# A change to a kernel

A Trainium2 kernel in raw Bass for eight cores. Each change is traced through the code before it is run; then its result is given, and at the end why.

## The inputs

From the reference program:

~~~python
kernel_name = 'mk_adaln_d1_jaxref_r8_4d2b70'
~~~

The reference program's inputs, by name, type and shape, before any split over the cores:

~~~text
L0_attn_x: float32 [8, 512, 128]
L0_attn_Wqkv: float32 [384, 128]
L0_attn_Wg: float32 [16, 128]
L0_attn_bg: float32 [16]
L0_attn_Wb: float32 [16, 128]
L0_attn_bb: float32 [16]
L0_attn_Wout: float32 [128, 128]
L0_ffn_norm1_w: float32 [128]
L0_ffn_norm2_w: float32 [128]
L0_ffn_wq: float32 [128, 128]
L0_ffn_wk: float32 [128, 128]
L0_ffn_wv: float32 [128, 128]
L0_ffn_wo: float32 [128, 128]
L0_ffn_router_w: float32 [128, 8]
L0_ffn_sh_gate: float32 [128, 256]
L0_ffn_sh_up: float32 [128, 256]
L0_ffn_sh_down: float32 [256, 128]
L0_ffn_e_gate: float32 [8, 128, 256]
L0_ffn_e_up: float32 [8, 128, 256]
L0_ffn_e_down: float32 [8, 256, 128]
L0_c: float32 [8, 128]
L0_wmod: float32 [128, 768]
~~~

## The kernel

This version passes the check below. Parts that the changes do not touch are left out, as marked.

~~~python
from contextlib import ExitStack
import concourse.bass as bass
from concourse import mybir
F32 = mybir.dt.float32
BF16 = mybir.dt.bfloat16
F32R = mybir.dt.float32r
ALU = mybir.AluOpType
ACT = mybir.ActivationFunctionType
AX = mybir.AxisListType.X
AXY = mybir.AxisListType.XY
P = 128
def adaln_block(nc, x, c, wmod, w_in, w_out, biases, w_attn, w_rout, norms, w_experts, out):
    T, D = x.shape
    H = (w_in.shape[1] - 3 * D) // 2
    DH = D // H
    NT = T // P
    E = w_rout.shape[1]
    FF = w_experts.shape[2] // 3
    NF = FF // P
    NE = E + 1
    LN_EPS, RMS_EPS, L2_EPS = 1e-5, 1e-6, 1e-12
    SCALE = float(DH) ** -0.5
    assert D == P and NT * P == T
    NSEG = P // H
    L = T // NSEG
    C = DH
    N = L // C
    R = 2 * DH
    HALF = N // 2
    PAIRED = 3
    PAIRED0 = 2
    WARM_START = 10
    WARM_H = 4
    WARM_TRANSFERS = 7
    WARM_SCORES = 1
    WARM_NORM = 4
    RHS_AT = 2
    NO = 4
    QPART = (0, 0, 0, 1, 1, 2)
    KPART = (0, 1, 2, 0, 1, 0)
    ROWS = DH * len(QPART)
    MROWS = 3
    NP = H // 2
    HT, TPH = T // 2, NT // 2
    NU = 2 * TPH
    PLACED = 2
    GP = 3
    GC = DH + 1
    NM = NE * NF
    LAG = 10
    NA = 8
    NGU = 4
    FIRST_WEIGHED = (3, 5)
    WPARTS = 2
    rows_dram = nc.dram_tensor("score_rows", [2, NP - PLACED, 2, DH, len(QPART), T], BF16, kind="Internal").ap()
    comb_dram = nc.dram_tensor("combine_rows", [2, TPH * E, P], F32, kind="Internal").ap()
    top = ExitStack()
    with top:
        def sem(name):
            return top.enter_context(nc.semaphore(name))
        def sb(name, shape, dt=F32, stack=top):
            return stack.enter_context(nc.sbuf_tensor(name, shape, dt))
        psum = top.enter_context(nc.psum_tensor("psum", [P, 8, 512], F32))
        def bank(i):
            return psum[:, i, :]
# ... lines 66 to 83 left out
        ones_rows = sb("ones_rows", [P, 1])
        v_ext = sb("v_ext", [P, NT, H, 32])
# ... lines 86 to 160 left out
        with ExitStack() as gdn:
            def gb(name, shape, dt=F32):
                return sb(name, shape, dt, gdn)
            c_col = gb("c_col", [P, 1])
# ... lines 165 to 172 left out
            PPS = sum(N * (C - j) * R for j in range(C))
# ... lines 174 to 201 left out
            TB = C * HALF * R * DH
# ... lines 203 to 207 left out
            SS, SD = (NSEG - 1) * DH * DH, (NSEG - 1) * D
# ... lines 209 to 211 left out
            sbd = tb1[:, 2 * SS + SD:2 * SS + 2 * SD].rearrange("p (s c) -> p s c", c=D)
            assert L * R + 2 * NSEG * D + T <= TB and 2 * SS + 2 * SD <= TB
            py = gb("py", [P, N, C, R])
            tr = gb("tr", [P, N, DH, DH])
            sprod = gb("sprod", [P, N, R, DH, DH + 1])
            sh = gb("sh", [P, N + 1, R, DH])
            rep = gb("rep", [P, NSEG, H, DH])
            head_mask = gb("head_mask", [P, H])
            row_mask = gb("row_mask", [P, DH])
            cprod = gb("cprod", [P, NSEG - 1, DH, DH + 1])
            start = gb("start", [P, NSEG, DH])
        ffn = top.enter_context(ExitStack())
        def fb(name, shape, dt=F32):
            return sb(name, shape, dt, ffn)
        qs = fb("qs", [P, NP, T], BF16)
        ks = fb("ks", [P, 2, NP, T], BF16)
        w_hi = fb("w_hi", [P, NE, 3 * FF], F32R)
        w_lo = fb("w_lo", [P, NE, 3 * FF], F32R)
        w_raw = fb("w_raw", [P, 2, 3 * FF])
        t512 = fb("t512", [P, NT, D])
        xf = fb("xf", [P, NT, D])
        xr = fb("xr", [P, NT, D])
        sums = fb("sums", [P, NT])
        rstd_f = fb("rstd_f", [P, NT])
        hTf = fb("hTf", [P, T])
        parts = fb("parts", [P, 2, 3, T], BF16)
        rest = fb("rest", [P, 2, T])
        negm = fb("negm", [P, 2, TPH, 2])
        mrest = fb("mrest", [P, 2, 2, TPH, 2])
        NX = 4
        mrows = fb("mrows", [P, 2, HT], BF16)
        ex = fb("ex", [P, NX, 2, 2 * HT])
        cb_first = fb("cb_first", [P, E, TPH, P])
        after = ex[:, :, :, :].rearrange("p b k t -> p (b k t)")
        SL = max(NGU * HT, 2 * 2 * HT)
        sl = after[:, 0:NGU * HT].rearrange("p (b t) -> p b t", t=HT)
        cb = (cb_first, after[:, SL:SL + E * HT].rearrange("p (e t n) -> p e t n", e=E, n=P))
        hid = ks[:, :, :, :].rearrange("p g j t -> p (g j t)").bitcast(F32).rearrange("p (b t) -> p b t", t=HT)
        NH = hid.shape[1]
        ct = fb("ct", [P, 2, HT])
        rc = fb("rc", [P, TPH, 2 * GP])
        ctx = fb("ctx", [P, NT, D])
        ctxT = fb("ctxT", [P, T])
        x3 = fb("x3", [P, NT, D])
        h2T = fb("h2T", [P, T])
        rt = fb("rt", [P, 5, TPH, E])
        r1 = fb("r1", [P, 8, TPH])
        comb = fb("comb", [P, TPH, E])
        combT = fb("combT", [TPH * E, P])
        h2_hi = fb("h2_hi", [P, T], F32R)
        h2_lo = fb("h2_lo", [P, T], F32R)
        act_hi = fb("act_hi", [P, NA, HT], F32R)
        act_lo = fb("act_lo", [P, NA, HT], F32R)
        dT = fb("dT", [P, T])
        s_ao = sem("attention1_out")
# ... lines 267 to 283 left out
        s_p3 = [sem(f"{name}_third_part") for name in "qk"]
        s_k0 = sem("first_keys_out_dve")
        s_v = sem("v_out")
        s_ring = sem("ring_units")
        s_rows_set = sem("score_rows_initialised")
        s_stored = [sem(f"{name}_parts_stored") for name in "qk"]
        s_spread = [sem(f"{name}_rows_loaded") for name in "qk"]
        s_rel_act = sem("ring_released_act")
        s_rel_dve = sem("ring_released_dve")
        s_beside = sem("maxima_beside_q")
# ... lines 294 to 327 left out
        NWA, NWF = 3, 3
        turns = [(h, p) for h in range(2) for p in range(NP)]
        NW = len(turns)
# ... lines 331 to 337 left out
        TAIL = (("context_rows", 1, 3), ("output_projection", 6, 4), ("residual", 6, 4), ("rms", 7, 6),
# ... lines 339 to 343 left out
        LAST_SLOT = max(at for _, at, _ in TAIL)
        FIRST_TAIL = (NP + 2) * NU + 4
        def tail_at(h, slot):
            return [(kind, h, 0) for kind, *at in TAIL if at[h] == slot]
# ... lines 348 to 371 left out
        def expert_steps():
# ... lines 373 to 378 left out
            for u in range(2 * NM + LAG):
# ... lines 380 to 398 left out
                if u - LAG == NM + 9:
                    steps.append(("block_out", 0, 0))
            return steps + [("down_out", 1, 0), ("block_out", 1, 0)]
        order = [("place_q", 0, 0), ("place_k", 0, 0)]
        for w in range(NW + 2):
            order += attention_window(w)
        left = [step for e in range(NE) for step in [("weights_high", e, 0)] + [("weights_low", e, i) for i in range(WPARTS)] if step not in order]
        order += left
        order += expert_steps()
        readers = {"place_q": (s_rel_act, "place_q"), "place_k": (s_rel_act, "place_k"), "maxima": (s_rel_act, "maxima"),
                   "scores": (s_rel_dve, "scores"), "context": (s_rel_dve, "context"),
                   "context_rows": (s_rel_act, "context_rows"), "output_projection": (s_rel_dve, "residual"),
                   "h2_rows": (s_rel_act, "h2_rows"), "logits": (s_rel_dve, "best_logit"),
                   "combine_rows": (s_rel_dve, "combine_out"), "block_out": (s_rel_dve, "block_out")}
        second_down = ("down", NM, 0)
        ring = [u for u in order if u[0] in readers or u == second_down]
        place_of = {u: i for i, u in enumerate(ring)}
        def released(u):
            reader, kind = readers[u[0]]
            until = order.index((kind, u[1], u[2])) + 1
            kinds = [k for r, k in readers.values() if r is reader]
            return reader, sum(1 + (s[0] == "place_k" and s[1] > 0) for s in order[:until] if s[0] in kinds)
        def ring_bank(u):
            return bank(place_of[u] % 3)
        def tiles(h):
            return range(h * TPH, (h + 1) * TPH)
        def half_of(h):
            return slice(h * HT, (h + 1) * HT)
        block = top.enter_context(nc.Block())
        @block.sync
        def _(sp):
            sp.dma_start(x_tok[:, :, :], x.rearrange("(t p) d -> p t d", p=P)).then_inc(s_x, 16)
            sp.dma_start(w_in_sb[:, :], w_in).then_inc(s_w, 16)
            sp.dma_start(bias_sb[:, :], biases).then_inc(s_w, 16)
            sp.dma_start(w_out_sb[:, :], w_out).then_inc(s_w, 16)
            sp.dma_start(w_attn_sb[:, :, :], w_attn).then_inc(s_wf, 16)
            sp.dma_start(w_rout_sb[:, :], w_rout).then_inc(s_wf, 16)
            sp.dma_start(norm_w[:, :], norms).then_inc(s_wf, 16)
            sp.wait_ge(s_oT, 1)
            for e in range(2):
                sp.dma_start(w_raw[:, e, :], w_experts[:, e, :]).then_inc(s_we[e], 16)
            def store(i, first, n, part, broadcast, ready, value):
                sp.wait_ge(ready, value)
                src = parts[PLACED * 2 * DH:P, i, part:part + 1, :] if broadcast else parts[PLACED * 2 * DH:P, i, part:part + n, :]
                if broadcast and n > 1:
                    src = src.broadcast_to([P - PLACED * 2 * DH, n, T])
                dst = rows_dram[i].rearrange("p g d r t -> (p g d) r t")
                sp.dma_start(dst[:, first:first + n, :], src).then_inc(s_stored[i], 16)
            store(0, 0, 3, 0, True, s_p1, 1)
            store(1, 5, 1, 0, True, s_p1, 2)
            store(0, 3, 2, 1, True, s_p2, 1)
            store(1, 3, 2, 0, False, s_p2, 2)
            store(0, 5, 1, 2, True, s_p3[0], 1)
            store(1, 0, 3, 0, False, s_p3[1], 1)
            sp.wait_ge(s_rows_set, 1)
            for i in range(2):
                sp.wait_ge(s_stored[i], 16 * 3)
                for g in range(2):
                    dst = (ks[:, g] if i else qs)[64 * g:64 * g + ROWS, PLACED:NP, :]
                    sp.dma_start(dst, rows_dram[i, :, g].rearrange("p d r t -> (d r) p t")).then_inc(s_spread[i], 16)
            for e in range(2, NE):
                sp.wait_ge(s_wlo, WPARTS * (e - 1))
                sp.dma_start(w_raw[:, e % 2, :], w_experts[:, e, :]).then_inc(s_we[e % 2], 16)
            for h in range(2):
                sp.wait_ge(s_cmT, h + 1)
                sp.dma_start(comb_dram[h], combT[:, :]).then_inc(s_cst, 16)
                sp.wait_ge(s_cst, 16 * (h + 1))
                if h:
                    sp.wait_ge(s_pv, 2 * NW)
                spread = comb_dram[h].rearrange("(t e) n -> e t n", e=E)
                per = E // 4
                for e in range(E):
                    sp.dma_start(cb[h][:, e], spread[e].partition_broadcast(P)).then_inc(s_cld[h][e // per], 16)
            for tt in range(NT):
                sp.wait_ge(s_fin, tt + 1)
                sp.dma_start(out[tt * P:(tt + 1) * P, :], x_tok[:, tt, :]).then_inc(s_st, 16)
            sp.wait_ge(s_st, 16 * NT)
            sp.wait_ge(s_cst, 32)
        @block.gpsimd
        def _(pool):
            done = [0]
            def link(ins):
                done[0] += 1
                ins.then_inc(s_pch, 1)
                pool.wait_ge(s_pch, done[0])
# ... lines 484 to 494 left out
            def root(s_from, value, src, small, dst, s_to):
                n = dst.shape[1]
                pool.wait_ge(s_from, value)
                link(pool.tensor_tensor(above[:, 0:n], src, eps_wide[:, small, 0:n], ALU.add))
                pool.tensor_tensor(dst, above[:, 0:n], minus_half[:, 0:n], ALU.pow).then_inc(s_to, 1)
            root(s_var, NT, mv[:, :, 1], 0, rstd[:, :], s_rstd)
# ... lines 501 to 534 left out
            link(pool.memset(place[:, :, :, :, :], 0.0))
            heads = ident[:, 0:PLACED * 2 * DH].rearrange("p (j g d) -> p j g d", g=2, d=DH)
            for i, plan in enumerate((QPART, KPART)):
                for r, part in enumerate(plan):
                    dst = place[:, i, part].rearrange("p j (g c) -> p j g c", g=2)[:, :, :, r:ROWS:len(QPART)]
                    pool.tensor_copy(dst, heads).then_inc(s_place, 1)
            pool.wait_ge(s_wz, 1)
# ... lines 542 to 544 left out
            for i in range(PAIRED):
                pool.wait_ge(s_tb, C + 2 * i + 2)
                pool.tensor_tensor(tb[:, 1, 2 * i], tb[:, 1, 2 * i], tb[:, 1, 2 * i + 1], ALU.add).then_inc(s_tb_pairs, 1)
            link(pool.memset(v_ext[:, :, :, :], 0.0))
            for j in range(GP):
                pool.memset(v_ext[:, :, :, :].rearrange("p t (j g) c -> p t j g c", g=2)[:, :, j:NP:GP, :, GC * j + DH], 1.0).then_inc(s_place, 1)
            pool.memset(mpad[:, :, :, :], 0.0).then_inc(s_place, 1)
            pool.wait_ge(s_place, 1 + GP + 2 * len(QPART))
            for n in range(1, N - 1):
                pool.wait_ge(s_py, 1 + n // HALF)
                pool.wait_ge(s_state, n)
                if n > NO:
                    pool.wait_ge(s_ops_step, n - NO)
                pool.tensor_tensor(oprod[:, n % NO], py[:, n, :, DH:R].unsqueeze(2).broadcast_to([P, C, R, DH]),
                                   sh[:, n].unsqueeze(1).broadcast_to([P, C, R, DH]), ALU.mult).then_inc(s_op, 1)
            pool.wait_ge(s_pps, 2)
            link(pool.memset(qs[:, PLACED:NP, :], 0.0))
            for g in range(2):
                own, other = slice(64 * g, 64 * (g + 1)), slice(64 * (1 - g), 64 * (2 - g))
                link(pool.memset(ks[own, g, PLACED:NP, :], 1.0))
                link(pool.memset(ks[other, g, :, :], 0.0))
            pool.sem_inc(s_rows_set, 1)
            root(s_var2, NT, mv[:, :, 1], 0, rstd[:, :], s_rstd2)
            root(s_rms, NT, sums[:, :], 1, rstd_f[:, :], s_rmss)
            def split_maxima(w):
                pool.wait_ge(*released(("scores", w, NU - 1)))
                if w >= 2:
                    pool.wait_ge(s_ring, place_of[("maxima", w - 2, 0)] + 1)
                hi, mid, lo = (mpad[:, w % 2].rearrange("p t (g c) -> p t g c", g=2)[:, :, :, ROWS + i] for i in range(MROWS))
                m, a, b = negm[:, w % 2], mrest[:, w % 2, 0], mrest[:, w % 2, 1]
                link(pool.tensor_copy(hi, m))
                link(pool.tensor_tensor(a, m, hi, ALU.subtract))
                link(pool.tensor_copy(mid, a))
                pool.tensor_tensor(lo, a, mid, ALU.subtract).then_inc(s_mpart, 1)
            def maxima_beside(w):
                h, p = turns[w]
                pool.wait_ge(*released(("maxima", w, 0)))
                if p >= PLACED:
                    pool.wait_ge(s_spread[0], 32)
                pool.tensor_tensor(qs[:, p, half_of(h)], mrows[:, w % 2, :], qs[:, p, half_of(h)], ALU.add).then_inc(s_beside, 1)
            def weights_low(e, i):
                pool.wait_ge(s_whi, e + 1)
                piece = slice(i * 3 * FF // WPARTS, (i + 1) * 3 * FF // WPARTS)
                pool.tensor_tensor(w_lo[:, e, piece], w_raw[:, e % 2, piece], w_hi[:, e, piece], ALU.subtract).then_inc(s_wlo, 1)
            def hidden_low(u):
                pool.wait_ge(s_ahi, u + 1)
                pool.tensor_tensor(act_lo[:, u % NA, :], hid[:, u % NH, :], act_hi[:, u % NA, :], ALU.subtract).then_inc(s_alo, 1)
            for kind, a, b in order:
                if kind == "split":
                    split_maxima(a)
# ... lines 595 to 598 left out
                elif kind == "rms_root":
                    mine = slice(a * TPH, (a + 1) * TPH)
                    root(s_rms2, (a + 1) * TPH, sums[:, mine], 1, rstd_f[:, mine], s_rms2s)
                elif kind == "difference_exp" and a == 1:
                    pool.wait_ge(s_dd, 2)
                    pool.tensor_tensor(r1[:, 5, :], e_base[:, 0:TPH], r1[:, 4, :], ALU.pow).then_inc(s_de, 1)
                elif kind == "block_residual":
                    mine = slice(a * TPH, (a + 1) * TPH)
                    pool.wait_ge(s_x3, (a + 1) * TPH)
                    link(pool.tensor_tensor(t512[:, mine, :], x3[:, mine, :], rows[:, 3, :].unsqueeze(1).broadcast_to([P, TPH, D]), ALU.mult))
                    pool.tensor_tensor(x_tok[:, mine, :], x_tok[:, mine, :], t512[:, mine, :], ALU.add).then_inc(s_y0, 1)
                elif kind == "hidden":
                    hidden_low(a)
        @block.scalar
        def _(act):
# ... lines 614 to 621 left out
            act.wait_ge(s_xnT, 1)
            act.activation(hT[:, :], bank(2), ACT.Identity, scale=scale_shift[:, 1:2], bias=scale_shift[:, 0:1]).then_inc(s_hT, 1)
            for g in (0, 2):
                act.wait_ge(s_proj, g + 1)
# ... lines 626 to 635 left out
            for i in range(2):
                act.activation(gl[:, i, :], bank(2)[:, i * L:(i + 1) * L], ACT.Sigmoid, bias=bias_sb[:, i:i + 1]).then_inc(s_gates_out, 1)
            act.wait_ge(s_ss, 1)
            act.activation(ss[:, :, :], ss[:, :, :], ACT.Sqrt).then_inc(s_norm, 1)
# ... lines 640 to 642 left out
            for f in range(2):
# ... lines 644 to 648 left out
                lo = 1 - f
                act.activation(tr[:, at + lo:at + HALF], src[:, lo:, DH:R, :], ACT.Copy).then_inc(s_tbo, 1)
                act.activation(sprod[:, at + lo:at + HALF, 0:DH, :, DH], src[:, lo:, 0:DH, :], ACT.Copy).then_inc(s_tbo, 1)
                act.wait_ge(s_pps, f + 1)
                act.activation(py[:, at:at + HALF].rearrange("p n i r -> p (n i r)"), bank(2 + f), ACT.Copy).then_inc(s_py, 1)
            act.wait_ge(s_ops_step, HALF - 1)
            act.activation(o16[:, 0:L // 2, :].rearrange("p t r -> p (t r)"), bank(4), ACT.Copy).then_inc(s_o16, 1)
# ... lines 656 to 660 left out
            def by_token_out(turn, g):
                act.wait_ge(s_t1, turn + 1)
                dst = tok16[:, g // 2, :, :, 4 * (g % 2):4 * (g % 2) + 4].rearrange("t s h r -> t r (s h)")
                act.activation(dst, psum[0:L, g, :].rearrange("t (r c) -> t r c", r=4), ACT.Copy).then_inc(s_tok, 1)
# ... lines 665 to 682 left out
            act.wait_ge(s_xrT, 2)
            act.activation(hTf[:, 0:T // 2], bank(6)[:, 0:T // 2], ACT.Copy, scale=norm_w[:, 0:1]).then_inc(s_hTf, 1)
            for i in range(2):
                act.wait_ge(s_qk, i + 1)
                act.activation(parts[:, i, 0, :], bank(3 + i), ACT.Copy).then_inc(s_p1, 1)
            for i in range(2):
                act.wait_ge(s_rest, i + 1)
                act.activation(parts[:, i, 1, :], rest[:, i, :], ACT.Copy).then_inc(s_p2, 1)
            def placed_q(p):
                u = ("place_q", p, 0)
                act.wait_ge(s_ring, place_of[u] + 1)
                act.activation(qs[:, p, :], ring_bank(u), ACT.Copy).then_inc(s_rel_act, 1)
            def placed_k(p):
                u = ("place_k", p, 0)
                act.wait_ge(s_ring, place_of[u] + 1)
                for g in range(1 if p == 0 else 2):
                    own = slice(64 * g, 64 * (g + 1))
                    act.activation(ks[own, g, p, :], ring_bank(u)[own], ACT.Identity, bias=ones_rows[own, 0:1]).then_inc(s_rel_act, 1)
            def maxima_out(w):
                u = ("maxima", w, 0)
                act.wait_ge(s_ring, place_of[u] + 1)
                if w >= 2:
                    act.wait_ge(s_beside, w - 1)
                act.activation(mrows[:, w % 2, :], ring_bank(u)[:, 0:HT], ACT.Copy).then_inc(s_rel_act, 1)
            def exponentials(n):
                act.wait_ge(s_x2, n + 1)
                if n >= NX:
                    act.wait_ge(s_pv, n - NX + 1)
                act.activation(ex[:, n % NX], psum[:, 3 + 2 * (n % 2):5 + 2 * (n % 2), :], ACT.Exp, scale=SCALE).then_inc(s_ex, 1)
            def weighted(g):
                if g == len(groups) - 1:
                    act.activation(pause[:, :], eps_wide[:, 0, 0:1], ACT.Silu)
                act.wait_ge(s_pv, 2 * groups[g][-1] + 2)
                if g >= 2:
                    act.wait_ge(s_ring, place_of[("context", g - 2, 0)] + 1)
                act.activation(ct[:, g % 2, :], bank(7)[:, 0:HT], ACT.Copy).then_inc(s_ct, 1)
            def weights_high(e):
                act.wait_ge(s_we[e % 2], 16 * (e // 2 + 1))
                act.activation(w_hi[:, e, :], w_raw[:, e % 2, :], ACT.Copy).then_inc(s_whi, 1)
            def context_rows_out(h):
                u = ("context_rows", h, 0)
                act.wait_ge(s_ring, place_of[u] + 1)
                act.activation(ctxT[:, half_of(h)], ring_bank(u)[:, 0:HT], ACT.Copy).then_inc(s_rel_act, 1)
            def squares(h):
                for tt in tiles(h):
                    act.wait_ge(s_x3, tt + 1)
                    act.activation(t512[:, tt, :], x3[:, tt, :], ACT.Square, accum_out=sums[:, tt:tt + 1]).then_inc(s_rms2, 1)
            def h2_rows_out(h):
                u = ("h2_rows", h, 0)
                act.wait_ge(s_ring, place_of[u] + 1)
                act.activation(h2T[:, half_of(h)], ring_bank(u)[:, 0:HT], ACT.Copy, scale=norm_w[:, 1:2]).then_inc(s_rel_act, 1)
                act.wait_ge(*released(u))
                act.activation(h2_hi[:, half_of(h)], h2T[:, half_of(h)], ACT.Copy).then_inc(s_h2hi, 1)
            def silu(u):
                act.wait_ge(s_gu, u + 1)
                act.activation(sl[:, u % NGU, :], bank(3 + u % NGU)[:, 0:HT], ACT.Silu).then_inc(s_sl, 1)
            def hidden_high(u):
                if u % NM < NF:
                    act.wait_ge(s_prod, u + 1)
                else:
                    act.wait_ge(s_wtd, u + 1 - (u // NM + 1) * NF)
                if u >= NA:
                    act.wait_ge(s_dn, u - NA + 1)
                act.activation(act_hi[:, u % NA, :], hid[:, u % NH, :], ACT.Copy).then_inc(s_ahi, 1)
            for kind, a, b in order:
                if kind == "place_q":
# ... lines 749 to 775 left out
                elif kind == "down_out":
                    act.wait_ge(s_dn, (a + 1) * NM)
                    src = ring_bank(second_down) if a else bank(7)
                    act.activation(dT[:, half_of(a)], src[:, 0:HT], ACT.Copy, scale=gb_col[:, 0:1]).then_inc(s_dT, 1)
        @block.vector
        def _(dve):
            count = [0]
            def link(ins):
                count[0] += 1
                ins.then_inc(s_vch, 1)
                dve.wait_ge(s_vch, count[0])
# ... lines 787 to 799 left out
            link(dve.tensor_copy(gb_col[:, :], bank(1)[:, 2:3]))
            dve.tensor_scalar(scale_shift[:, 1:2], bank(1)[:, 1:2], 1.0, None, ALU.add).then_inc(s_cols, 1)
            dve.wait_ge(s_rstd, 1)
            dve.wait_ge(s_var, NT)
# ... lines 804 to 826 left out
            for i in range(2):
                dve.wait_ge(s_sq, i + 1)
                dve.tensor_reduce(ss[:, i, :], sq[:, i].rearrange("p d t -> p t d"), AX, ALU.add).then_inc(s_ssum, 1)
            dve.wait_ge(s_ssum, 2)
            link(dve.tensor_scalar(ss[:, :, :], ss[:, :, :], L2_EPS * L2_EPS, None, ALU.max))
# ... lines 832 to 835 left out
            def decay(k):
                link(dve.tensor_tensor(flat[:, :, k * C:C * C:C + 1], flat[:, :, (k - 1) * C:(C - 1) * C:C + 1], a[:, :, k:C], ALU.mult))
# ... lines 838 to 868 left out
            for f in range(2):
# ... lines 870 to 873 left out
                if f == 0:
                    for i in range(C - 2 * PAIRED0, C, 2):
                        dve.wait_ge(s_tb, i + 2)
                        dve.tensor_tensor(tb[:, 0, i], tb[:, 0, i], tb[:, 0, i + 1], ALU.add).then_inc(s_tb_pairs0, 1)
            dve.wait_ge(s_tbo, 1)
            dve.wait_ge(s_mask, 1)
            dve.sem_inc(s_state, 1)
            for n in range(1, N):
                if n in (1, HALF):
                    dve.wait_ge(s_tbo, 3 if n == 1 else 5)
                link(dve.tensor_tensor(sprod[:, n, :, :, 0:DH], sh[:, n].unsqueeze(2).broadcast_to([P, R, DH, DH]),
                                       tr[:, n].rearrange("p j k -> p k j").unsqueeze(1).broadcast_to([P, R, DH, DH]), ALU.mult))
# ... lines 886 to 912 left out
            def row_of(j):
                return rows[:, j, :].unsqueeze(1).broadcast_to([P, NT, D])
            for tt in range(NT):
                dve.wait_ge(s_ao, tt // 2 * 2 + 2)
# ... lines 917 to 926 left out
            for tt in range(NT):
                dve.scalar_tensor_tensor(xf[:, tt, :], t512[:, tt, :], rstd[:, tt:tt + 1], rows[:, 1, :], ALU.mult, ALU.add).then_inc(s_xf, 1)
            dve.wait_ge(s_xf, NT)
            dve.wait_ge(s_rmss, 1)
            for tt in range(NT):
                dve.tensor_scalar(xr[:, tt, :], xf[:, tt, :], rstd_f[:, tt:tt + 1], None, ALU.mult).then_inc(s_xr, 1)
            dve.wait_ge(s_xrT, NT)
            dve.wait_ge(s_normw, 1)
            dve.tensor_scalar(hTf[:, T // 2:T], bank(7)[:, 0:T // 2], norm_w[:, 0:1], None, ALU.mult).then_inc(s_hTf_dve, 1)
            for i in range(2):
                dve.wait_ge(s_p1, i + 1)
                dve.tensor_tensor(rest[:, i, :], bank(3 + i), parts[:, i, 0, :], ALU.subtract).then_inc(s_rest, 1)
            for i in range(2):
                dve.wait_ge(s_p2, i + 1)
                dve.wait_ge(s_rest, i + 1)
                dve.tensor_tensor(parts[:, i, 2, :], rest[:, i, :], parts[:, i, 1, :], ALU.subtract).then_inc(s_p3[i], 1)
            def values_out(j):
                for tt in range(NT):
                    pairs = v_ext[:, tt].rearrange("p (j g) c -> p j g c", g=2)[:, j:NP:GP, :, GC * j:GC * j + DH]
                    dve.tensor_copy(pairs, bank(5).rearrange("p (t j g d) -> p t j g d", t=NT, g=2, d=DH)[:, tt, j:NP:GP]).then_inc(s_v, 1)
            dve.wait_ge(s_vp, 1)
            for j in range(GP - 1):
                values_out(j)
            u = ("place_k", 0, 0)
            dve.wait_ge(s_ring, place_of[u] + 1)
            second = slice(64, P)
            dve.tensor_scalar(ks[second, 1, 0, :], ring_bank(u)[second], ones_rows[second, 0:1], None, ALU.add).then_inc(s_k0, 1)
            values_out(GP - 1)
            def row_maximum(w, i):
                u = ("scores", w, i)
                dve.wait_ge(s_ring, place_of[u] + 1)
                if i == 0 and w >= 2:
                    dve.wait_ge(s_mpart, w - 1)
                dve.tensor_reduce(negm[:, w % 2, i // 2, i % 2:i % 2 + 1], ring_bank(u), AX, ALU.max, negate=True).then_inc(s_rel_dve, 1)
            def context(g):
                u = ("context", g, 0)
                h, first = turns[groups[g][0]]
                n = 2 * len(groups[g])
                dve.wait_ge(s_ring, place_of[u] + 1)
                got = ring_bank(u)[:, 0:TPH * 2 * GP * GC].rearrange("p (t h c) -> p t h c", t=TPH, c=GC)[:, :, 0:n]
                link(dve.reciprocal(rc[:, :, 0:n], got[:, :, :, DH]))
                mine = ctx[:, h * TPH:(h + 1) * TPH, 2 * first * DH:(2 * first + n) * DH]
                link(dve.tensor_tensor(mine.rearrange("p t (h d) -> p t h d", d=DH),
                                       got[:, :, :, 0:DH], rc[:, :, 0:n].unsqueeze(3).broadcast_to([P, TPH, n, DH]), ALU.mult))
                dve.sem_inc(s_rel_dve, 1)
                dve.sem_inc(s_ctx, 1)
            def residual(h):
                u = ("output_projection", h, 0)
                dve.wait_ge(s_ring, place_of[u] + 1)
                for tt in tiles(h):
                    at = tt % TPH * D
                    dve.tensor_tensor(x3[:, tt, :], xf[:, tt, :], ring_bank(u)[:, at:at + D], ALU.add).then_inc(s_x3, 1)
                dve.wait_ge(s_x3, (h + 1) * TPH)
                dve.sem_inc(s_rel_dve, 1)
            def rms_scale(h):
                dve.wait_ge(s_rms2s, h + 1)
                for tt in tiles(h):
                    dve.tensor_scalar(xr[:, tt, :], x3[:, tt, :], rstd_f[:, tt:tt + 1], None, ALU.mult).then_inc(s_xr2, 1)
            def h2_rest(h):
                dve.wait_ge(s_h2hi, h + 1)
                dve.tensor_tensor(h2_lo[:, half_of(h)], h2T[:, half_of(h)], h2_hi[:, half_of(h)], ALU.subtract).then_inc(s_h2lo, 1)
            def wide(i):
                return r1[:, i, :].unsqueeze(2).broadcast_to([P, TPH, E])
            def best_logit(h):
                u = ("logits", h, 0)
                dve.wait_ge(s_ring, place_of[u] + 1)
                lg = ring_bank(u)[:, 0:TPH * E].rearrange("p (t e) -> p t e", t=TPH)
                link(dve.tensor_reduce(r1[:, 1, :], lg, AX, ALU.max))
                link(dve.tensor_tensor(rt[:, 0], lg, wide(1), ALU.subtract))
                dve.sem_inc(s_rel_dve, 1)
                dve.sem_inc(s_lgm, 1)
            def first_of(pick):
                link(dve.tensor_reduce(r1[:, 1, :], pick, AX, ALU.max))
                link(dve.tensor_tensor(pick, pick, wide(1), ALU.is_equal))
            def find_first():
                link(dve.scalar_tensor_tensor(rt[:, 2], rt[:, 0], 0.0, rank[:, :, :], ALU.is_ge, ALU.mult))
                first_of(rt[:, 2])
            def find_second():
                link(dve.scalar_tensor_tensor(rt[:, 3], rt[:, 2], -3e38, rt[:, 0], ALU.mult, ALU.add))
                link(dve.tensor_reduce(r1[:, 3, :], rt[:, 3], AX, ALU.max))
                link(dve.tensor_tensor(rt[:, 4], rt[:, 3], wide(3), ALU.is_equal))
                link(dve.tensor_tensor(rt[:, 4], rt[:, 4], rank[:, :, :], ALU.mult))
                first_of(rt[:, 4])
            def difference(h):
                dve.wait_ge(s_lge, h + 1)
                link(dve.tensor_reduce(r1[:, 2, :], rt[:, 1], AX, ALU.add))
                link(dve.reciprocal(r1[:, 2, :], r1[:, 2, :]))
                link(dve.tensor_tensor(rt[:, 1], rt[:, 1], rt[:, 4], ALU.mult))
                link(dve.tensor_reduce(r1[:, 4, :], rt[:, 1], AX, ALU.add))
                link(dve.scalar_tensor_tensor(r1[:, 4, :], r1[:, 4, :], 1.0, r1[:, 2, :], ALU.subtract, ALU.mult))
                dve.sem_inc(s_dd, 1)
            def shares(h):
                dve.wait_ge(s_de, h + 1)
                link(dve.tensor_scalar(r1[:, 6, :], r1[:, 5, :], 1.0, None, ALU.add))
                link(dve.reciprocal(r1[:, 6, :], r1[:, 6, :]))
                link(dve.tensor_tensor(r1[:, 7, :], r1[:, 5, :], r1[:, 6, :], ALU.mult))
            def combine():
                link(dve.tensor_tensor(rt[:, 2], rt[:, 2], wide(6), ALU.mult))
                link(dve.tensor_tensor(rt[:, 4], rt[:, 4], wide(7), ALU.mult))
                link(dve.tensor_tensor(comb[:, :, :], rt[:, 2], rt[:, 4], ALU.add))
                dve.sem_inc(s_cm, 1)
            def combine_out(h):
                u = ("combine_rows", h, 0)
                dve.wait_ge(s_ring, place_of[u] + 1)
                if h:
                    dve.wait_ge(s_cst, 16)
                link(dve.tensor_copy(combT[:, :], ring_bank(u)[0:TPH * E, 0:P]))
                dve.sem_inc(s_rel_dve, 1)
                dve.sem_inc(s_cmT, 1)
            def product(u):
                dve.wait_ge(s_sl, u + 1)
                if u >= NH:
                    dve.wait_ge(s_alo, u - NH + 1)
                dve.tensor_tensor(hid[:, u % NH, :], bank(3 + u % NGU)[:, HT:2 * HT], sl[:, u % NGU, :], ALU.mult).then_inc(s_prod, 1)
            def weigh(u):
                h, e = u // NM, u % NM // NF - 1
                if u % NF == 0 and e % (E // 4) == 0:
                    dve.wait_ge(s_cld[h][e // (E // 4)], 16 * (E // 4))
                dve.wait_ge(s_prod, u + 1)
                dve.tensor_tensor(hid[:, u % NH, :], hid[:, u % NH, :], cb[h][:, e].rearrange("p t n -> p (t n)"), ALU.mult).then_inc(s_wtd, 1)
            def block_out(h):
                u = ("block_out", h, 0)
                dve.wait_ge(s_y0, h + 1)
                dve.wait_ge(s_ring, place_of[u] + 1)
                for tt in tiles(h):
                    at = tt % TPH * P
                    dve.tensor_tensor(x_tok[:, tt, :], x_tok[:, tt, :], ring_bank(u)[:, at:at + P], ALU.add).then_inc(s_fin, 1)
            for kind, a, b in order:
                if kind == "scores":
# ... lines 1056 to 1085 left out
        def _(pe):
            def keep_warm(n, dst, rhs):
                for _ in range(n):
                    pe.matmul(dst, ident[:, :], rhs, start=True, stop=True)
# ... lines 1090 to 1112 left out
            def lanes_of(b, comp):
                for d in range(DH):
                    src = qkv[:, comp].rearrange("p s (h d) -> p d (s h)", d=DH)[:, d, :]
                    last = pe.transpose(bank(b)[:, d * L:(d + 1) * L], src, ident[0:L, 0:L])
                last.then_inc(s_lanes, 1)
# ... lines 1118 to 1148 left out
            def output_factors(f):
                half = slice(f * HALF, (f + 1) * HALF)
                dst = bank(2 + f).rearrange("p (n i r) -> p n i r", n=HALF, r=R)
                for j in range(C):
                    pe.wait_ge(s_pp, j + 1)
                    pe.matmul(dst[:, :, j:C, :], ident[:, :], pp[j][:, half], start=(j == 0), stop=False, skip_group_check=True)
                pe.wait_ge(s_qg, 1)
                pe.matmul(dst[:, :, :, DH:R], ident[:, :], qg[:, half], start=False, stop=True, skip_group_check=True).then_inc(s_pps, 1)
            transfers(0)
            output_factors(0)
# ... lines 1159 to 1219 left out
            def by_token(b, lhsT, rhs, n=D):
                for tt in range(NT):
                    last = pe.matmul(bank(b)[:, tt * n:(tt + 1) * n], lhsT[:, tt * P:(tt + 1) * P], rhs, start=(tt == 0), stop=True, skip_group_check=True)
                return last
            pe.wait_ge(s_oT, 1)
            for tt in range(NT):
                dst = bank(4 + tt // 2)[:, tt % 2 * D:(tt % 2 + 1) * D]
                pe.matmul(dst, oT[:, tt * P:(tt + 1) * P], w_out_sb[:, :], start=False, stop=True, skip_group_check=True).then_inc(s_ao, 1)
            pe.wait_ge(s_var2, NT)
            keep_warm(WARM_NORM, bank(2), oT[:, :])
# ... lines 1230 to 1238 left out
            def take(u):
                i = place_of[u]
                if i >= 3:
                    pe.wait_ge(*released(ring[i - 3]))
                return ring_bank(u)
            def placement(kind, p):
                i = 0 if kind == "place_q" else 1
                dst = take((kind, p, 0))
                pe.wait_ge(s_p3[i], 1)
                pe.wait_ge(s_place, 1 + GP + 2 * len(QPART))
                for part in range(3):
                    last = pe.matmul(dst, place[:, i, part, p, :], parts[:, i, part, :], start=(part == 0), stop=(part == 2))
                last.then_inc(s_ring, 1)
            def scores(w, i):
                h, p = turns[w]
                dst = take(("scores", w, i))
                if w == 0 and i == 0:
                    pe.wait_ge(s_rows_set, 1)
                    pe.wait_ge(s_k0, 1)
                if i == 0 and p < PLACED:
                    pe.wait_ge(*released(("place_k", p, 0)))
                elif i == 0:
                    for loaded in s_spread:
                        pe.wait_ge(loaded, 32)
                if w == 0 and i == TPH * 2 - 1:
                    keep_warm(WARM_SCORES, bank(7)[:, 0:HT], oT[:, 0:HT])
                tt, g = h * TPH + i // 2, i % 2
                pe.matmul(dst, qs[:, p, tt * P:(tt + 1) * P], ks[:, g, p, :], start=True, stop=True).then_inc(s_ring, 1)
            def maxima(w):
                dst = take(("maxima", w, 0))
                pe.wait_ge(s_mpart, w + 1)
                for tt in range(TPH):
                    last = pe.matmul(dst[:, tt * P:(tt + 1) * P], mpad[:, w % 2, tt, :], ident_bf[:, :], start=(tt == 0), stop=True, skip_group_check=True)
                last.then_inc(s_ring, 1)
            def shifted(w, j):
                h, p = turns[w]
                n = 2 * w + j
                if j == 0:
                    pe.wait_ge(s_beside, w + 1)
                if n >= 2:
                    pe.wait_ge(s_ex, n - 1)
                elif n == 0:
                    pe.wait_ge(s_v, GP * NT)
                    pe.wait_ge(s_rest, 2)
                for i in range(2):
                    kt = 2 * j + i
                    for g in range(2):
                        last = pe.matmul(bank(3 + 2 * (n % 2) + i)[:, half_of(g)], ks[:, g, p, kt * P:(kt + 1) * P], qs[:, p, half_of(h)], start=True, stop=True, skip_group_check=True)
                last.then_inc(s_x2, 1)
            def values(w, j):
                p = turns[w][1]
                n, g_turns = 2 * w + j, groups[group_of[w]]
                first, final = n == 2 * g_turns[0], n == 2 * g_turns[-1] + 1
                pe.wait_ge(s_ex, n + 1)
                if first and group_of[w]:
                    pe.wait_ge(s_ct, group_of[w])
                for i in range(2):
                    for g in range(2):
                        at = 32 * (2 * i + g)
                        last = pe.matmul(bank(7)[at:at + 32, 0:HT], v_ext[:, 2 * j + i, 2 * p + g, :], ex[:, n % NX, i, half_of(g)],
                                         start=first, stop=final, tile_position=(0, at))
                last.then_inc(s_pv, 1)
            def contexts(g):
                dst = take(("context", g, 0))
                pe.wait_ge(s_ct, g + 1)
                n = 2 * GP * GC
                for tt in range(TPH):
                    last = pe.matmul(dst[:, tt * n:(tt + 1) * n], ct[:, g % 2, tt * P:(tt + 1) * P], gather[:, :, :, :].rearrange("p j g c -> p (j g c)"),
                                     start=(tt == 0), stop=True, skip_group_check=True)
                last.then_inc(s_ring, 1)
            def transposed(u, src, h):
                dst = take(u)
                for i, tt in enumerate(tiles(h)):
                    last = pe.transpose(dst[:, i * P:(i + 1) * P], src[:, tt, :], ident[:, :])
                last.then_inc(s_ring, 1)
            def projected(u, lhsT, rhs, h, n):
                dst = take(u)
                for i, tt in enumerate(tiles(h)):
                    last = pe.matmul(dst[:, i * n:(i + 1) * n], lhsT[:, tt * P:(tt + 1) * P], rhs, start=(i == 0), stop=True, skip_group_check=True)
                last.then_inc(s_ring, 1)
            def exactly(dst, w, rhs_hi, rhs_lo, start, stop):
                e, columns = w
                pe.matmul(dst, w_hi[:, e, columns], rhs_hi, start=start, stop=False, skip_group_check=True)
                pe.matmul(dst, w_lo[:, e, columns], rhs_hi, start=False, stop=False, skip_group_check=True)
                return pe.matmul(dst, w_hi[:, e, columns], rhs_lo, start=False, stop=stop, skip_group_check=True)
            def weights(u, which):
                at = which * FF + u % NF * P
                return u % NM // NF, slice(at, at + P)
            def gate_up(u):
                h = u // NM
                if u % NM == 0:
                    pe.wait_ge(s_h2lo, h + 1)
                if u < NM and u % NF == 0:
                    pe.wait_ge(s_wlo, WPARTS * (u // NF + 1))
                if u >= NGU:
                    pe.wait_ge(s_prod, u - NGU + 1)
                else:
                    pe.wait_ge(s_ex, 2 * NW - 1 + u // 2)
                dst = bank(3 + u % NGU)
                exactly(dst[:, 0:HT], weights(u, 0), h2_hi[:, half_of(h)], h2_lo[:, half_of(h)], True, True)
                exactly(dst[:, HT:2 * HT], weights(u, 1), h2_hi[:, half_of(h)], h2_lo[:, half_of(h)], True, True).then_inc(s_gu, 1)
            def down(u):
                if u == 0:
                    pe.wait_ge(s_ct, len(groups))
                dst = take(second_down) if u == NM else ring_bank(second_down) if u > NM else bank(7)
                pe.wait_ge(s_alo, u + 1)
                exactly(dst[:, 0:HT], weights(u, 2), act_hi[:, u % NA, :], act_lo[:, u % NA, :], u % NM == 0, u % NM == NM - 1).then_inc(s_dn, 1)
                if u == NM:
                    pe.sem_inc(s_ring, 1)
            for kind, a, b in order:
# ... lines 1349 to 1373 left out
                elif kind == "combine_rows":
                    pe.wait_ge(s_cm, a + 1)
                    pe.transpose(take(u)[0:TPH * E, 0:P], comb[:, :, :].rearrange("p t e -> p (t e)"), ident[:, :]).then_inc(s_ring, 1)
                elif kind == "gate_up":
                    gate_up(a)
                elif kind == "down":
                    down(a)
                elif kind == "block_out":
                    pe.wait_ge(s_dT, a + 1)
                    dst = take(u)
                    for i, tt in enumerate(tiles(a)):
                        last = pe.transpose(dst[:, i * P:(i + 1) * P], dT[:, tt * P:(tt + 1) * P], ident[:, :])
                    last.then_inc(s_ring, 1)
NCORES = 8
def build(nc, shapes):
    args = [nc.dram_tensor(name, shape, F32, kind="ExternalInput").ap() for name, shape in shapes]
    out = nc.dram_tensor("out", shapes[0][1], F32, kind="ExternalOutput").ap()
    adaln_block(nc, *args, out)
def kernel(L0_attn_x, L0_attn_Wqkv, L0_attn_Wg, L0_attn_bg, L0_attn_Wb, L0_attn_bb, L0_attn_Wout,
# ... lines 1393 to 1397 left out
    def arr(a):
        return np.ascontiguousarray(a)
    x = arr(L0_attn_x)
    D = x.shape[2]
    H = L0_attn_Wg.shape[0]
    w_in = arr(np.concatenate([arr(L0_attn_Wqkv), arr(L0_attn_Wg), arr(L0_attn_Wb)], axis=0).T)
    biases = arr(np.tile(np.stack([arr(L0_attn_bg), arr(L0_attn_bb)], axis=1), (P // H, 1)))
# ... lines 1405 to 1421 left out
~~~

## The check

Each version is built for the chip and then run in the instruction-level simulator with its race detector on. The run must end, and the outputs must be finite and agree with the reference within bounds. A version can fail by a data race, a semaphore race, a deadlock, NaN or inf, wrong values, a read of memory that it has not written, or a refusal by the build. The simulator fills memory that was never written with NaN and refuses most reads of bytes that still belong to an earlier tile.

## Change 1, to the kernel above

~~~diff
--- before.py
+++ after.py
@@ -224,7 +224,7 @@
         def fb(name, shape, dt=F32):
             return sb(name, shape, dt, ffn)
         qs = fb("qs", [P, NP, T], BF16)
-        ks = fb("ks", [P, 2, NP, T], BF16)
+        ks = fb("ks", [P, NP, T], BF16)
         w_hi = fb("w_hi", [P, NE, 3 * FF], F32R)
         w_lo = fb("w_lo", [P, NE, 3 * FF], F32R)
         w_raw = fb("w_raw", [P, 2, 3 * FF])
@@ -246,8 +246,8 @@
         SL = max(NGU * HT, 2 * 2 * HT)
         sl = after[:, 0:NGU * HT].rearrange("p (b t) -> p b t", t=HT)
         cb = (cb_first, after[:, SL:SL + E * HT].rearrange("p (e t n) -> p e t n", e=E, n=P))
-        hid = ks[:, :, :, :].rearrange("p g j t -> p (g j t)").bitcast(F32).rearrange("p (b t) -> p b t", t=HT)
-        NH = hid.shape[1]
+        NH = 16
+        hid = fb("hid", [P, NH, HT])
         ct = fb("ct", [P, 2, HT])
         rc = fb("rc", [P, TPH, 2 * GP])
         ctx = fb("ctx", [P, NT, D])
@@ -417,13 +417,15 @@
             reader, kind = readers[u[0]]
             until = order.index((kind, u[1], u[2])) + 1
             kinds = [k for r, k in readers.values() if r is reader]
-            return reader, sum(1 + (s[0] == "place_k" and s[1] > 0) for s in order[:until] if s[0] in kinds)
+            return reader, sum(s[0] in kinds for s in order[:until])
         def ring_bank(u):
             return bank(place_of[u] % 3)
         def tiles(h):
             return range(h * TPH, (h + 1) * TPH)
         def half_of(h):
             return slice(h * HT, (h + 1) * HT)
+        def head(g):
+            return slice(64 * g, 64 * (g + 1))
         block = top.enter_context(nc.Block())
         @block.sync
         def _(sp):
@@ -454,7 +456,7 @@
             for i in range(2):
                 sp.wait_ge(s_stored[i], 16 * 3)
                 for g in range(2):
-                    dst = (ks[:, g] if i else qs)[64 * g:64 * g + ROWS, PLACED:NP, :]
+                    dst = (ks if i else qs)[64 * g:64 * g + ROWS, PLACED:NP, :]
                     sp.dma_start(dst, rows_dram[i, :, g].rearrange("p d r t -> (d r) p t")).then_inc(s_spread[i], 16)
             for e in range(2, NE):
                 sp.wait_ge(s_wlo, WPARTS * (e - 1))
@@ -559,10 +561,7 @@
                                    sh[:, n].unsqueeze(1).broadcast_to([P, C, R, DH]), ALU.mult).then_inc(s_op, 1)
             pool.wait_ge(s_pps, 2)
             link(pool.memset(qs[:, PLACED:NP, :], 0.0))
-            for g in range(2):
-                own, other = slice(64 * g, 64 * (g + 1)), slice(64 * (1 - g), 64 * (2 - g))
-                link(pool.memset(ks[own, g, PLACED:NP, :], 1.0))
-                link(pool.memset(ks[other, g, :, :], 0.0))
+            link(pool.memset(ks[:, PLACED:NP, :], 1.0))
             pool.sem_inc(s_rows_set, 1)
             root(s_var2, NT, mv[:, :, 1], 0, rstd[:, :], s_rstd2)
             root(s_rms, NT, sums[:, :], 1, rstd_f[:, :], s_rmss)
@@ -695,9 +694,8 @@
             def placed_k(p):
                 u = ("place_k", p, 0)
                 act.wait_ge(s_ring, place_of[u] + 1)
-                for g in range(1 if p == 0 else 2):
-                    own = slice(64 * g, 64 * (g + 1))
-                    act.activation(ks[own, g, p, :], ring_bank(u)[own], ACT.Identity, bias=ones_rows[own, 0:1]).then_inc(s_rel_act, 1)
+                n = HT if p == 0 else T
+                act.activation(ks[:, p, 0:n], ring_bank(u)[:, 0:n], ACT.Identity, bias=ones_rows[:, 0:1]).then_inc(s_rel_act, 1)
             def maxima_out(w):
                 u = ("maxima", w, 0)
                 act.wait_ge(s_ring, place_of[u] + 1)
@@ -949,8 +947,7 @@
                 values_out(j)
             u = ("place_k", 0, 0)
             dve.wait_ge(s_ring, place_of[u] + 1)
-            second = slice(64, P)
-            dve.tensor_scalar(ks[second, 1, 0, :], ring_bank(u)[second], ones_rows[second, 0:1], None, ALU.add).then_inc(s_k0, 1)
+            dve.tensor_scalar(ks[:, 0, HT:T], ring_bank(u)[:, HT:T], ones_rows[:, 0:1], None, ALU.add).then_inc(s_k0, 1)
             values_out(GP - 1)
             def row_maximum(w, i):
                 u = ("scores", w, i)
@@ -1263,7 +1260,7 @@
                 if w == 0 and i == TPH * 2 - 1:
                     keep_warm(WARM_SCORES, bank(7)[:, 0:HT], oT[:, 0:HT])
                 tt, g = h * TPH + i // 2, i % 2
-                pe.matmul(dst, qs[:, p, tt * P:(tt + 1) * P], ks[:, g, p, :], start=True, stop=True).then_inc(s_ring, 1)
+                pe.matmul(dst, qs[head(g), p, tt * P:(tt + 1) * P], ks[head(g), p, :], start=True, stop=True, tile_position=(64 * g, 0)).then_inc(s_ring, 1)
             def maxima(w):
                 dst = take(("maxima", w, 0))
                 pe.wait_ge(s_mpart, w + 1)
@@ -1283,7 +1280,8 @@
                 for i in range(2):
                     kt = 2 * j + i
                     for g in range(2):
-                        last = pe.matmul(bank(3 + 2 * (n % 2) + i)[:, half_of(g)], ks[:, g, p, kt * P:(kt + 1) * P], qs[:, p, half_of(h)], start=True, stop=True, skip_group_check=True)
+                        last = pe.matmul(bank(3 + 2 * (n % 2) + g)[:, half_of(i)], ks[head(g), p, kt * P:(kt + 1) * P], qs[head(g), p, half_of(h)],
+                                         start=True, stop=True, tile_position=(64 * g, 0), skip_group_check=True)
                 last.then_inc(s_x2, 1)
             def values(w, j):
                 p = turns[w][1]
@@ -1295,7 +1293,7 @@
                 for i in range(2):
                     for g in range(2):
                         at = 32 * (2 * i + g)
-                        last = pe.matmul(bank(7)[at:at + 32, 0:HT], v_ext[:, 2 * j + i, 2 * p + g, :], ex[:, n % NX, i, half_of(g)],
+                        last = pe.matmul(bank(7)[at:at + 32, 0:HT], v_ext[:, 2 * j + i, 2 * p + g, :], ex[:, n % NX, g, half_of(i)],
                                          start=first, stop=final, tile_position=(0, at))
                 last.then_inc(s_pv, 1)
             def contexts(g):
~~~

### Trace

1. The hunks in diff order.
- `ks` becomes `[P, NP, T]`. `hid` becomes its own buffer with `NH = 16`.
- `released` counts one increment per unit. `head(g)` names rows 64g to 64g+63.
- The spread DMA writes `ks` rows directly. Pool's memset of `ks` becomes one call.
- ACT's `placed_k` takes all partitions, with columns `0:n`. The DVE part of key 0 takes all partitions and columns `HT:T`.
- `scores` and `shifted` contract 64 rows at `tile_position=(64 * g, 0)`. `shifted` exchanges g and i in its bank and half.
- `values` reads `ex[:, n % NX, g, half_of(i)]`.

2. Sizes. T must fill a bank of 512 fp32, so NT=4, TPH=2 and HT=256. With D=128, the six-part rows plus three maxima rows must fit 64, and the layout `4 * (g % 2)` with four lanes per bank is consistent with DH=8. Then H=16, NP=8 and ROWS=48. The old `hid` had 2·8·512·2/4/256 = 16 blocks, so `NH = 16` keeps every modulus.

3. Space. `ks` falls from 16384 to 8192 bytes per partition and `hid` adds 16384, a net growth of 8192. Several top allocations are not printed, so no exact total can be formed. With E=8 and FF=256, the feed-forward buffers come to about 172 KB and the visible top buffers to about 25 KB. That is below the roughly 208 KiB usable, so no refusal follows.

4. Does the moved layout disturb memory that the first phase still uses? The `ffn` stack reuses the `gdn` addresses. Pool's early memsets touch `qs` and `ks` only. `qs` keeps its place, and the new 8 KiB of `ks` lie in the old 16 KiB. The expert loads into the shifted `w_raw` follow `sp.wait_ge(s_oT, 1)`, and `hid` is written only by `product`, far later. The printed lines show no new early overlay.

5. Is every row of `ks` written before it is read? For p from 2 to 7, `link(pool.memset(ks[:, PLACED:NP, :], 1.0))` writes all 128 rows. `s_rows_set` follows, and then the DMA writes rows 0–47 and 64–111. For p=1 ACT writes 512 columns. For p=0 ACT writes 0–255 and DVE writes 256–511. The zero blocks are no longer needed, because `qs[head(g), ...]` excludes the other head's rows. Rows 48–50 and 112–114 still hold ones beside the maxima, and `qs` is zero in the remaining rows. The bytes are defined.

6. Semaphore counts. Formerly `placed_k(1)` incremented `s_rel_act` twice and `placed_k(0)` once. Now each call increments once, and `sum(s[0] in kinds for s in order[:until])` counts once. `s_k0` still has one increment, and `scores(0, 0)` waits for it as well as for `released(("place_k", 0, 0))`. The loads still give 32 on each `s_spread`. No wait is left short.

7. Do the row tiles collide in `scores`? Unit i=0 uses rows 0–63 and i=1 uses rows 64–127; they are separate ring units. The first two scores units take adjacent ring places or have other units between them. A later unit that reaches the same bank calls `take`, which waits for the release of `ring[i - 3]`, hence for the reader of the finished matmul. So two scores row tiles never hold one bank together. The operands start at partitions 0 and 64, matching the tile position.

8. Do they collide in `shifted`? For n=0: i=0 writes bank 3 with g=0 and bank 4 with g=1, columns 0–255. i=1 writes the same banks, columns 256–511. Bank 3 sees only row tile 0, and bank 4 only row tile 64. For n=1 the banks are 5 and 6; for n=2, `s_ex` at 1 frees 3 and 4. The last n=31 uses 5 and 6 after `s_ex` reaches 30. The exchange keeps each row tile in its own bank. Each output is a single `start=True` product, so clearing a bank's bits loses no sum.

9. Does the exponential data still match? `exponentials` copies the two banks unchanged to `ex[:, n % NX]`, so the second index is now g and the half is i. `values` reads g and `half_of(i)` against `v_ext[:, 2 * j + i, 2 * p + g, :]`. At n=31 the slot is 3, with the same mapping. The values agree.

10. The split of key 0. ACT runs `act.wait_ge(s_ring, place_of[u] + 1)` and then `act.activation(ks[:, p, 0:n], ring_bank(u)[:, 0:n], ...)` with n=256. DVE runs `dve.wait_ge(s_ring, place_of[u] + 1)` and then reads `ring_bank(u)[:, HT:T]`. `order` begins with place_q 0 and place_k 0, so the place is 1: both engines wait for `s_ring` to reach 2, and both read bank 1.

11. Is there another edge between these two reads? ACT's read is followed by its `s_rel_act` increment, which DVE does not wait for here. DVE's read gives `s_k0`, which PE waits for and ACT does not. DVE first does `values_out(0)` and `values_out(1)` behind `s_vp`; ACT first does `placed_q(0)`. Neither sequence contains an increment that places one key read after the other in the printed lines.

12. Do disjoint columns make this safe? The old split gave ACT partitions 0–63 and DVE partitions 64–127, disjoint quadrants of one bank. The new split gives both engines all four quadrants of bank 1, at bytes 0–1023 and 1024–2047. The Trainium skill on PSUM states that two engines on one bank × quadrant collide, ScalarE and VectorE reads against each other included, even at disjoint columns. It asks for a guard by bank and quadrant, not by address. The columns do not close this.

13. Remaining places. DVE and ACT write disjoint columns of `ks[:, 0]` in SBUF, so those writes are safe. `ones_rows` supplied both 64-row groups before, so its full `[P, 1]` read introduces no unset row. `hid` loses only its alias; its own reuse remains guarded by `s_alo`, and `hidden_high` by `s_prod` or `s_wtd`.

14. Weighing. Layout, counts and row tiles close. The finding is the unordered pair of reads of bank 1 by ACT and DVE on the same quadrants, which comes early, before the first scores. Whether it becomes an overlap depends on timing, and it is a read against a read, so detection is less certain than for a write. The forecast is a PSUM bank conflict, reported as a data race.

Verdict before the run: it fails with a data race (chance of passing: 39 in 100).

### Result

The version failed with a data race.

~~~text
PsumBankConflict: PSUM bank conflict (core 0): Activation READ(psum) and the earlier DVE READ(psum) both use PSUM bank 1, partitions 0-31, and nothing orders them: the earlier instruction is DVE instruction #170 and engine Activation is only synchronized with DVE instructions through #161.
Prior Instruction I-1384 : DVE TensorScalarPtr wait:S[ring_units]>=2 out=[dt.bfloat16@ks_set+256:[[4096, 128], [1, 256]]] in=[dt.float32@psum_set+768:[[4096, 128], [1, 256]], dt.float32@ones_rows_set:[[1, 128], [1, 1]]] op0=AluOpType.add reverse0=False op1=AluOpType.bypass reverse1=False apply_transpose=False is_tensor_scalar_addr=False is_scalar_tensor_tensor=False is_tensor_tensor_scan=False negate_second_output=False  update:S[first_keys_out_dve]++1
Current Instruction I-666 : ACT Activation wait:S[ring_units]>=2 out=[dt.bfloat16@ks_set:[[4096, 128], [1, 256]]] in=[dt.float32@psum_set+512:[[4096, 128], [1, 256]], dt.float32@ones_rows_set:[[1, 128], [1, 1]], 1, 0] func=ActivationFunctionType.Identity  update:S[ring_released_act]++1
~~~

## Trying a fix

Steps 10 to 12 found it. ACT's `placed_k(0)` (I-666) and DVE `TensorScalarPtr` #170 (I-1384) wait alike for `ring_units` 2 and read PSUM bank 1; ACT is synchronized with DVE only through #161. Restoring the 64-row split separates quadrants without adding a wait and leaves `ks` compact.

~~~diff
--- before.py
+++ after.py
@@ -695,6 +695,6 @@
                 u = ("place_k", p, 0)
                 act.wait_ge(s_ring, place_of[u] + 1)
-                n = HT if p == 0 else T
-                act.activation(ks[:, p, 0:n], ring_bank(u)[:, 0:n], ACT.Identity, bias=ones_rows[:, 0:1]).then_inc(s_rel_act, 1)
+                own = slice(0, 64 if p == 0 else P)
+                act.activation(ks[own, p, :], ring_bank(u)[own], ACT.Identity, bias=ones_rows[own, 0:1]).then_inc(s_rel_act, 1)
             def maxima_out(w):
                 u = ("maxima", w, 0)
@@ -948,5 +948,6 @@
             u = ("place_k", 0, 0)
             dve.wait_ge(s_ring, place_of[u] + 1)
-            dve.tensor_scalar(ks[:, 0, HT:T], ring_bank(u)[:, HT:T], ones_rows[:, 0:1], None, ALU.add).then_inc(s_k0, 1)
+            second = slice(64, P)
+            dve.tensor_scalar(ks[second, 0, :], ring_bank(u)[second], ones_rows[second, 0:1], None, ALU.add).then_inc(s_k0, 1)
             values_out(GP - 1)
             def row_maximum(w, i):
~~~

ACT reads partitions 0-63 of bank 1 and DVE 64-127, so no quadrant is shared. Together they still write every row and column of `ks[:, 0]`, each with one increment, so `released` and `s_k0` keep their counts. No space is added. The remaining risk is a later fault that the stop hid, in the 64-row matmuls or in the buffers moved by the smaller `ks`; the traced waits and mappings make that unlikely. Chance of passing: 87 in 100.

The patched version passed the check.

The pass confirms, in the simulator, that the quadrant split removes the conflict and that no second fault lay behind it; the patched version was not run on a chip. The patch cures the fault: the two reads stay unordered and may still overlap, on disjoint partitions. It gives up only the column split of key 0; the compact `ks`, the separate `hid` and the 64-row matmuls stay. The printed code shows no other such split without a wait.

## Why change 1 failed

The deciding rule is in the Trainium skill's page on PSUM: two engines on one bank × 32-partition quadrant collide, ScalarE and VectorE reads included, even at disjoint columns. Before the change ACT took rows 0 to 63 of key 0 and DVE rows 64 to 127, so no quadrant was shared and no wait was needed. By the page a chip is harmed if the reads overlap: status 1004 and mostly wrong data. Whether they overlap there was not run.

The trace in hindsight. The forecast was right. Step 12 decided it, on the unordered pair set out in steps 10 and 11.

Step 4 is false twice. "`hid` is written only by `product`": `weigh` also writes `hid[:, u % NH, :]`. "Pool's early memsets touch `qs` and `ks` only": Pool also clears `place`, `v_ext` and `mpad`. None of these three is an `ffn` buffer, and `weigh` writes a block only after `product` has, so the step's conclusion about the overlay is not touched.

Step 9 is false where it says that `exponentials` "copies the two banks unchanged": it applies `ACT.Exp` with `scale=SCALE`. Only the layout is kept, and the mapping of g and i that the step draws from it holds.

Step 3 rests its "visible top buffers to about 25 KB" on declarations left out: of the top SBUF buffers only `ones_rows` and `v_ext` are printed, 8196 bytes with the inferred shapes. The run shows that the build accepted the space.

The stride 4096 of `ks_set` in the message, with its 256 columns for HT, confirms NP·T = 8·512. The patched version bears out, for the simulator, the conclusions of steps 5 to 9 and 13, the split of key 0 aside. Step 14's doubt about detecting a read against a read is settled: it was reported.

To carry over. When a change divides the accesses to one PSUM bank between two engines, check that a wait orders them or that they use different 32-partition quadrants, reads against reads included; disjoint columns of one bank do not separate them.
